# A change to a kernel

A Trainium2 kernel in raw Bass. Each change is traced through the code before it is run; then its result is given, and at the end why.

## The inputs

From the reference program:

~~~python
kernel_name = 'mk_seq_postln_d1_jaxref_r8_d9f477'
~~~

The reference program's inputs, by name, type and shape:

~~~text
L0_attn_u: float32 [4, 1024, 256]
L0_attn_W_in: float32 [1288, 256]
L0_attn_conv_w: float32 [768, 1, 4]
L0_attn_conv_b: float32 [768]
L0_attn_dt_bias: float32 [8]
L0_attn_A_log: float32 [8]
L0_attn_D: float32 [8]
L0_attn_norm_w: float32 [512]
L0_attn_W_out: float32 [256, 512]
L0_ffn_gate_w: float32 [16, 256]
L0_ffn_sgate_w: float32 [1, 256]
L0_ffn_w13: float32 [16, 352, 256]
L0_ffn_w2: float32 [16, 256, 176]
L0_ffn_shared_gate_up_w: float32 [1408, 256]
L0_ffn_shared_down_w: float32 [256, 704]
~~~

## The kernel

This version passes the check below. Parts that the changes do not touch are left out, as marked.

~~~python
from contextlib import ExitStack
import concourse.bass as bass
from concourse import mybir
F32 = mybir.dt.float32
I32 = mybir.dt.int32
U32 = mybir.dt.uint32
ALU = mybir.AluOpType
ACT = mybir.ActivationFunctionType
AX = mybir.AxisListType
P = 128
DM = 256
KD = DM // P
DI = 512
KI = DI // P
NS = 128
NH = 8
HD = DI // NH
CONV = DI + 2 * NS
NG = CONV // P
GB, GC = KI, KI + 1
TAPS = 4
HALO = TAPS - 1
PROJ = 2 * DI + 2 * NS + NH
BATCH, SEQ = 4, 1024
CH = SEQ // P
NC = BATCH * CH
BLK = 512
QB = BLK // P
NE = 16
TOPK = 4
FI = 176
HF = FI // 2
NSL = 704 // FI
REGION = NC * P + P
TILES = NC * TOPK + NE
RING = 4
XW = DM + 2 * TOPK + 1
TOKEN = XW - 1
EPS = 1e-5
RANK = DM
TOT = RANK + NE
START = 1
def met(count):
    return START + count
def primed(count):
    return 16 + count
def prime(pool, kept, sems):
    for j, s in enumerate(sems):
        pool.dma_start(kept.spare[j:j + 1, :], kept.padrow[0:1, 0:1]).then_inc(s, 16)
def start(nc, sems):
    with nc.Block() as block:
        @block.sync
        def _(sp):
            for s in sems:
                sp.sem_inc(s, START)
class Steps:
    def __init__(self, eng, sem, base=0):
        self.eng, self.sem, self.base, self.n = eng, sem, base, 0
    def done(self, ins, apart=False):
        self.n += 1
        ins.then_inc(self.sem, 1)
        self.eng.wait_ge(self.sem, self.base + self.n)
        if apart:
            waits_end(self.eng)
def waits_end(eng):
    eng.nop(nofuse=True)
class Kept:
    def __init__(self, x_rows, sums, spare, ident, ones, half, padrow, iota_e, reg0, place, w13, banks):
        self.x_rows, self.sums, self.spare = x_rows, sums, spare
        self.ident, self.ones, self.half, self.padrow, self.iota_e = ident, ones, half, padrow, iota_e
        self.reg0, self.place, self.w13, self.banks = reg0, place, w13, banks
def bc(ap, where, shape):
    return ap.unsqueeze(where).to_broadcast(shape)
def build(nc, uT, u, w_in, conv_w, conv_b, dt_bias, a_log, d_skip, norm_w, w_out, gate, up, down, out):
    with ExitStack() as whole:
        def keep(name, shape, dt=F32):
            return whole.enter_context(nc.sbuf_tensor(name, shape, dt))
        kept = Kept(
            x_rows=nc.dram_tensor("x_rows", (NE * REGION, XW), F32, kind="Internal").ap(),
            sums=[nc.dram_tensor(f"sums{j}", (NC * P + P, DM), F32, kind="Internal").ap() for j in range(2)],
            spare=nc.dram_tensor("spare", (2, 1), F32, kind="Internal").ap(),
            ident=keep("ident", [P, P]),
            ones=keep("ones", [P, P]),
# ... lines 84 to 89 left out
            banks=[whole.enter_context(nc.psum_tensor(f"bank{i}", [P, 512], F32)) for i in range(8)],
# ... lines 91 to 94 left out
def mamba(nc, kept, uT, u, w_in, conv_w, conv_b, dt_bias, a_log, d_skip, norm_w, w_out, gate, up, down):
    ident, ones, half, place = kept.ident, kept.ones, kept.half, kept.place
    PA, PX, PG, PD, PY, PO = kept.banks[0:2], kept.banks[2], kept.banks[3], kept.banks[4:6], kept.banks[6], kept.banks[7]
    with ExitStack() as ctx:
        def sb(name, shape, dt=F32):
            return ctx.enter_context(nc.sbuf_tensor(name, shape, dt))
        looped = []
        def sem(name):
            looped.append(once(name))
            return looped[-1]
        def once(name):
            return ctx.enter_context(nc.semaphore(name))
# ... lines 107 to 118 left out
        later = sb("later", [P, P])
        before = sb("before", [P, P])
# ... lines 121 to 133 left out
        E = sb("E", [P, NH, P])
        M = sb("M", [P, NH, P])
# ... lines 136 to 147 left out
        res = sb("res", [P, DM])
        bst = sb("bst", [P, 6])
        mv = sb("mv", [P, 2])
        vare = sb("vare", [P, 1])
        rstd = sb("rstd", [P, 1])
        x1 = sb("x1", [P, 2, XW])
        shs = sb("shs", [P, 2, DM])
        x1T = sb("x1T", [P, 2, KD, P])
        tok_p = sb("tok_p", [P, 1])
        lg = sb("lg", [P, NE + 1])
# ... lines 158 to 166 left out
        sg = sb("sg", [P, 2])
# ... lines 168 to 177 left out
        consts = once("consts")
        setup = once("setup")
        uT_in = [sem("uT_in0"), sem("uT_in1")]
        u_in = [sem("u_in0"), sem("u_in1")]
        scattered = [once("scattered0"), once("scattered1")]
        x1_out = [sem("x1_out0"), sem("x1_out1")]
        shs_out = [sem("shs_out0"), sem("shs_out1")]
        w13_in = once("w13_in")
        zeroed = once("zeroed")
        pa_made = sem("pa_made")
        raw_in = sem("raw_in")
        conv_made = sem("conv_made")
# ... lines 190 to 218 left out
        res_ready = sem("res_ready")
        var_ready = sem("var_ready")
        std_ready = sem("std_ready")
        x1_ready = sem("x1_ready")
# ... lines 223 to 233 left out
        hT_made = sem("hT_made")
        hT_ready = sem("hT_ready")
        dn_made = sem("dn_made")
        shs_ready = sem("shs_ready")
        dve_own = once("dve_own")
        pool_own = once("pool_own")
        LOADS = 14
        CONSTS = 9
        DVE_BASE, DVE_TURN = 1, 15 + 2 * NG * (TAPS - 1) + CH * (11 + 3) + (CH - 1) * 2
        POOL_BASE = 5
        POOL_TURN = 3 * CH
        def at(c, w=P):
            return slice(c * w, c * w + w)
        def heads(ap):
            return ap.rearrange("p (h d) -> p h d", h=NH)
        def over(ap):
            return bc(ap, 2, [P, NH, HD])
# ... lines 251 to 259 left out
        PA_TURN = len(plan)
        assert PA_TURN % 2 == 0
        kinds = {"raw": (raw_in, 2 * NG), "z": (zs_ready, CH), "up": (h_ready, CH * NSL)}
        def bank_of(key):
            return PA[use[key] % 2]
# ... lines 265 to 273 left out
        with nc.Block() as block:
            @block.sync
            def _(sp):
                for t, src in ((win, w_in), (cw, conv_w), (cb, conv_b), (dtb, dt_bias), (ah, a_log),
                               (dsk, d_skip), (nw, norm_w), (wout, w_out), (gw, gate), (sdn, down[:, NE:])):
                    sp.dma_start(t[:], src).then_inc(loaded, 16)
                for s in range(NSL):
                    sp.dma_start(sup[:, s], up[:, NE + s]).then_inc(loaded, 16)
                with sp.Fori(0, BATCH) as b:
                    for k in range(2):
                        sp.wait_ge(zs_ready, met(b * CH))
                        sp.dma_start(uTb[:, k], uT[:, :, bass.ds(b * SEQ + k * BLK, BLK)]).then_inc(uT_in[k], 16)
                    for c in range(CH + 1):
                        if c < CH:
                            sp.wait_ge(res_ready, met(b * CH + max(c - 1, 0)))
                            sp.dma_start(ut[:, c % 2], u[bass.ds(b * SEQ + c * P, P), :]).then_inc(u_in[c % 2], 16)
                        if c:
                            rows = bass.ds(b * SEQ + (c - 1) * P, P)
                            sp.wait_ge(x1_ready, met(b * CH + c))
                            sp.dma_start(kept.sums[0][rows, :], x1[:, (c - 1) % 2, 0:DM]).then_inc(x1_out[(c - 1) % 2], 16)
                            sp.wait_ge(shs_ready, met(b * CH + c))
                            sp.dma_start(kept.sums[1][rows, :], shs[:, (c - 1) % 2]).then_inc(shs_out[(c - 1) % 2], 16)
                    part = NE // BATCH * KD * 2 * FI
                    sp.dma_start(kept.w13[:, bass.ds(b * part, part)],
                                 up[:, bass.ds(b * (NE // BATCH), NE // BATCH)].rearrange("p e k n -> p (e k n)")).then_inc(w13_in, 16)
                sp.wait_ge(consts, CONSTS)
                for j in range(2):
                    sp.dma_start(kept.sums[j][NC * P:NC * P + P, :], kept.padrow[:, 0:DM]).then_inc(zeroed, 16)
                for j in range(2):
                    sp.wait_ge(x1_out[j], met(NC // 2 * 16))
                    sp.wait_ge(shs_out[j], met(NC // 2 * 16))
                sp.wait_ge(zeroed, 2 * 16)
                sp.wait_ge(w13_in, BATCH * 16)
            @block.gpsimd
            def _(pool):
                pool.memset(ident[:], 0.0).then_inc(pool_own, 1)
                pool.memset(incl[:], 1.0).then_inc(pool_own, 1)
                pool.memset(later[:], 1.0).then_inc(pool_own, 1)
# ... lines 312 to 315 left out
                pool.iota(kept.iota_e[:], [[1, NE]], base=0, channel_multiplier=0,
                          allow_small_or_imprecise_dtypes=True).then_inc(consts, 1)
                pool.iota(tok_p[:], [[0, 1]], base=0, channel_multiplier=1,
                          allow_small_or_imprecise_dtypes=True).then_inc(consts, 1)
                pool.wait_ge(pool_own, POOL_BASE)
                pool.iota(kept.padrow[:, TOKEN:XW].bitcast(I32), [[0, 1]], base=NC * P, channel_multiplier=1).then_inc(consts, 1)
                pool.affine_select(out=ident[:], in_=ident[:], compare_op=ALU.not_equal, fill=1.0, base=0,
                                   pattern=[[-1, P]], channel_multiplier=1).then_inc(consts, 1)
                pool.affine_select(out=incl[:], in_=incl[:], compare_op=ALU.is_ge, fill=0.0, base=0,
                                   pattern=[[1, P]], channel_multiplier=-1).then_inc(consts, 1)
                pool.affine_select(out=later[:], in_=later[:], compare_op=ALU.is_ge, fill=0.0, base=-1,
                                   pattern=[[-1, P]], channel_multiplier=1).then_inc(consts, 1)
# ... lines 328 to 372 left out
            def _(pe):
# ... lines 374 to 376 left out
                with pe.Fori(0, BATCH) as b:
# ... lines 378 to 396 left out
                    def slice_down(c, s):
                        pe.wait_ge(hT_ready, met((b * CH + c) * NSL + s + 1))
                        if s == 0:
                            pe.wait_ge(shs_ready, met(b * CH + c))
                        for j in range(2):
                            mm = pe.matmul(PO[:, 0:DM], hT[:, s % 2, j], sdn[:, s, j],
                                           start=s == 0 and j == 0, stop=s == NSL - 1 and j == 1)
                        if s == NSL - 1:
                            mm.then_inc(dn_made, 1)
# ... lines 406 to 510 left out
                    def wait_pa_made(key):
                        act.wait_ge(pa_made, met(b * PA_TURN + use[key] + 1))
# ... lines 513 to 519 left out
                    def conv_silu(k, g):
                        act.wait_ge(conv_made, met((b * 2 + k) * NG + g + 1))
                        act.activation(xc[:, k, g], xc[:, k, g], ACT.Silu).then_inc(xc_ready, 1)
# ... lines 523 to 597 left out
            def _(dve):
# ... lines 599 to 605 left out
                w.then_inc(setup, 1)
                dve.tensor_scalar(kept.reg0[:], kept.iota_e[:], float(REGION), None, ALU.mult)
                dve.tensor_scalar(place[:], kept.iota_e[:], float(REGION), None, ALU.mult).then_inc(setup, 1)
                for j in range(2):
                    w = dve.tensor_scalar(x1[:, j, TOKEN:XW].bitcast(I32), tok_p[:], float((j - 2) * P), None, ALU.add)
                w.then_inc(setup, 1)
                dve.wait_ge(setup, 5)
                with dve.Fori(0, BATCH) as b:
                    own = Steps(dve, dve_own, DVE_BASE + b * DVE_TURN)
                    def conv(k, g):
                        dve.wait_ge(raw_in, met((b * 2 + k) * NG + g + 1))
                        if g == 0:
                            dve.wait_ge(y_made, met(b * CH))
                            dve.wait_ge(g_made, met(b * CH))
                        x = xc[:, k, g]
                        own.done(dve.tensor_scalar(x, raw[:, k, g, 0:BLK], cw[:, g, 0:1], cb[:, g:g + 1], ALU.mult, ALU.add))
                        for j in range(1, TAPS):
                            ins = dve.scalar_tensor_tensor(x, raw[:, k, g, j:j + BLK], cw[:, g, j:j + 1], x, ALU.mult, ALU.add)
                            if j < TAPS - 1:
                                own.done(ins)
                        ins.then_inc(conv_made, 1)
# ... lines 627 to 684 left out
                    for c in range(CH + 1):
# ... lines 686 to 732 left out
                        if c < CH:
                            dve.wait_ge(std_ready, met(n + 1))
                            dve.wait_ge(scattered[c % 2], primed((b * (CH // 2) + c // 2) * 16 * TOPK))
                            dve.wait_ge(x1_out[c % 2], met((b * (CH // 2) + c // 2) * 16))
                            dve.tensor_scalar(x1[:, c % 2, 0:DM], res[:], mv[:, 0:1], rstd[:], ALU.subtract,
                                              ALU.mult).then_inc(x1_ready, 1)
                            own.done(dve.tensor_scalar(x1[:, c % 2, TOKEN:XW].bitcast(I32), x1[:, c % 2, TOKEN:XW].bitcast(I32),
                                                       float(2 * P), None, ALU.add))
                        if c:
                            dve.wait_ge(dn_made, met(n))
                            dve.wait_ge(shs_out[(c - 1) % 2], met((b * (CH // 2) + (c - 1) // 2) * 16))
                            dve.tensor_scalar(shs[:, (c - 1) % 2], PO[:, 0:DM], sg[:, 1:2], None, ALU.mult).then_inc(shs_ready, 1)
                        if c < QB - 1:
                            conv(1, 2 * c)
                            conv(1, 2 * c + 1)
                    assert own.n == DVE_TURN, own.n
                dve.wait_ge(scattered[0], primed(NC // 2 * TOPK * 16))
                dve.wait_ge(scattered[1], primed(NC // 2 * TOPK * 16))
def experts(nc, kept, down):
    pX, pU, pH, pO = (kept.banks[2 * j:2 * j + 2] for j in range(4))
    w13 = kept.w13
    with ExitStack() as ctx:
        def sb(name, shape, dt=F32):
            return ctx.enter_context(nc.sbuf_tensor(name, shape, dt))
        def sem(name):
            return ctx.enter_context(nc.semaphore(name))
# ... lines 759 to 771 left out
        expert = sb("expert", [P, TILES])
        jumped = sb("jumped", [P, TILES])
        row = sb("row", [P, TILES])
        used = sb("used", [P, TILES])
        table = sb("table", [P, 2, TILES], I32)
        xr = sb("xr", [P, RING, XW])
        hit = sb("hit", [P, RING, TOPK])
        weight = sb("weight", [P, RING])
        token = sb("token", [P, RING], I32)
        xT = sb("xT", [P, 2, KD, P])
        gs = sb("gse", [P, 2, FI])
        hb = sb("hbe", [P, 2, FI])
        hT = sb("hTe", [HF, 2, 2, P])
        yo = sb("yo", [P, 2, DM])
        w2_in = sem("w2_in")
        nums = sem("nums")
        own_sem = sem("layout_own")
        pads_ready = sem("pads_ready")
        padded = sem("padded")
        table_ready = sem("table_ready")
        x_in = [sem(f"x_in{j}") for j in range(RING)]
        picked = sem("picked")
# ... lines 794 to 799 left out
        hT_ready = sem("hT_ready_e")
        d_made = sem("d_made")
        yo_ready = sem("yo_ready")
        added = [sem("added0"), sem("added1")]
        LAYOUT = 12
        def turns(eng, step):
            for k in range(RING):
                step(k, k, 0, True)
            with eng.Fori(1, TILES // RING) as i:
                for k in range(RING):
                    step(RING * i + k, k, i, False)
        with nc.Block() as block:
            @block.sync
            def _(sp):
                for e in range(0, NE, 4):
                    sp.dma_start(w2[:, e * 2 * DM:(e + 4) * 2 * DM],
                                 down[:, e:e + 4].rearrange("p e k n -> p (e k n)")).then_inc(w2_in, 16)
                sp.wait_ge(table_ready, 2)
                sp.wait_ge(padded, NE * 16)
                def load(t, k, turn, first):
                    at_row = sp.value_load(table[0:1, 1, bass.ds(t, 1)], min_val=0, max_val=NE * REGION - P)
                    if not first:
                        sp.wait_ge(xT_made, t - RING + 1)
                        sp.wait_ge(picked, t - RING + 1)
                    sp.dma_start(xr[:, k], kept.x_rows[bass.ds(at_row, P), :]).then_inc(x_in[k], 16)
                turns(sp, load)
            @block.gpsimd
            def _(pool):
                pool.iota(row_i[:], [[0, 1]], base=0, channel_multiplier=1,
                          allow_small_or_imprecise_dtypes=True).then_inc(nums, 1)
                pool.iota(tile_no[:], [[1, TILES]], base=0, channel_multiplier=0,
                          allow_small_or_imprecise_dtypes=True).then_inc(nums, 1)
                pool.memset(ones_e[:], 1.0).then_inc(nums, 1)
                prime(pool, kept, added)
                pool.wait_ge(pads_ready, 1)
                for e in range(NE):
                    pool.indirect_dma_start(
                        kept.x_rows, bass.IndirectOffsetOnAxis(ap=padi[:, e:e + 1].bitcast(U32), axis=0),
                        kept.padrow[:], None).then_inc(padded, 16)
                def add(t, k, turn, first):
                    pool.wait_ge(yo_ready, t + 1)
                    waits_end(pool)
                    pool.indirect_dma_start(
                        kept.sums[k % 2], bass.IndirectOffsetOnAxis(ap=token[:, k:k + 1].bitcast(U32), axis=0),
                        yo[:, k % 2], None, compute_op=ALU.add).then_inc(added[k % 2], 16)
                turns(pool, add)
                pool.wait_ge(added[0], primed(TILES // 2 * 16))
                pool.wait_ge(added[1], primed(TILES // 2 * 16))
            @block.tensor
            def _(pe):
                pe.wait_ge(table_ready, 2)
                pe.wait_ge(w2_in, NE // 4 * 16)
                def expert_of(t):
                    return pe.value_load(table[0:1, 0, bass.ds(t, 1)], min_val=0, max_val=NE - 1)
# ... lines 854 to 902 left out
            def _(act):
                def copy_rows(t, k):
                    act.wait_ge(xT_made, t + 1)
                    act.copy(xT[:, k % 2].rearrange("p k t -> p (k t)"), pX[k % 2][:, 0:DM]).then_inc(xT_ready, 1)
                def copy_hidden(t, k, first=False):
                    act.wait_ge(hT_made, t + 1)
                    if not first:
                        act.wait_ge(d_made, t - 1)
                    act.copy(hT[:, k % 2].rearrange("p k t -> p (k t)"), pH[k % 2][0:HF, 0:2 * P]).then_inc(hT_ready, 1)
                def gate(t, k):
                    act.wait_ge(u_made, t + 1)
                    act.activation(gs[:, k % 2], pU[k % 2][:, 0:FI], ACT.Silu).then_inc(gs_ready, 1)
                copy_rows(0, 0)
                for k in range(RING):
                    if k >= 1:
                        copy_hidden(k - 1, k - 1, first=k < 3)
                    gate(k, k)
                    copy_rows(k + 1, (k + 1) % RING)
                def four(turn, last):
                    for k in range(RING):
                        t = RING * turn + k
                        copy_hidden(t - 1, (k - 1) % RING)
                        gate(t, k)
                        if not (last and k == RING - 1):
                            copy_rows(t + 1, (k + 1) % RING)
                with act.Fori(1, TILES // RING - 1) as turn:
                    four(turn, False)
                four(TILES // RING - 1, True)
                copy_hidden(TILES - 1, 3)
            @block.vector
            def _(dve):
                own = Steps(dve, own_sem)
                dve.wait_ge(nums, 3)
                own.done(dve.tensor_scalar(pad[:], kept.place[:], row_i[:], None, ALU.add))
                dve.tensor_copy(padi[:], pad[:]).then_inc(pads_ready, 1)
                own.done(dve.tensor_tensor(cnt[:], kept.place[:], kept.reg0[:], ALU.subtract))
                own.done(dve.tensor_scalar(cnti[:], cnt[:], float(P - 1), None, ALU.add))
                own.done(dve.tensor_scalar(cnti[:], cnti[:], 7, None, ALU.arith_shift_right))
                own.done(dve.tensor_copy(tiles[:], cnti[:]))
                own.done(dve.tensor_tensor_scan(ends[:], ones_e[:], tiles[:], 0.0, ALU.mult, ALU.add))
                own.done(dve.tensor_scalar(jump[:], tiles[:], -float(P), float(REGION), ALU.mult, ALU.add))
                own.done(dve.tensor_tensor(past[:], bc(tile_no[:], 2, [P, TILES, NE]), bc(ends[:], 1, [P, TILES, NE]), ALU.is_ge))
                own.done(dve.tensor_tensor(pastj[:], past[:], bc(jump[:], 1, [P, TILES, NE]), ALU.mult))
                dve.tensor_reduce(expert[:], past[:], AX.X, ALU.add)
                own.done(dve.tensor_reduce(jumped[:], pastj[:], AX.X, ALU.add))
                own.done(dve.scalar_tensor_tensor(row[:], tile_no[:], float(P), jumped[:], ALU.mult, ALU.add))
                own.done(dve.tensor_scalar(used[:], expert[:], float(NE), None, ALU.is_lt))
                dve.tensor_tensor(table[:, 0], expert[:], used[:], ALU.mult).then_inc(table_ready, 1)
                dve.tensor_tensor(table[:, 1], row[:], used[:], ALU.mult).then_inc(table_ready, 1)
                assert own.n == LAYOUT, own.n
                def pick(t, k, turn, n):
                    dve.wait_ge(x_in[k], turn * 16 + 16)
                    dve.tensor_tensor(hit[:, k], xr[:, k, DM + TOPK:DM + 2 * TOPK],
                                      expert[:, bass.ds(t, 1)].to_broadcast([P, TOPK]), ALU.is_equal).then_inc(own_sem, 1)
                    dve.wait_ge(own_sem, n + 1)
                    dve.tensor_tensor(hit[:, k], hit[:, k], xr[:, k, DM:DM + TOPK], ALU.mult).then_inc(own_sem, 1)
                    dve.tensor_copy(token[:, k:k + 1], xr[:, k, TOKEN:XW].bitcast(I32)).then_inc(picked, 1)
                    dve.wait_ge(own_sem, n + 2)
                    dve.tensor_reduce(weight[:, k:k + 1], hit[:, k], AX.X, ALU.add).then_inc(own_sem, 1)
                def emit(t, k, n, before=None):
                    dve.wait_ge(own_sem, n)
                    dve.wait_ge(d_made, t + 1)
                    if before is not None:
                        dve.wait_ge(added[k % 2], primed(before * 16))
                    dve.tensor_scalar(yo[:, k % 2], pO[k % 2][:, 0:DM], weight[:, k:k + 1], None,
                                      ALU.mult).then_inc(yo_ready, 1)
                def hide(t, k):
                    dve.wait_ge(gs_ready, t + 1)
                    dve.tensor_tensor(hb[:, k % 2], gs[:, k % 2], pU[k % 2][:, FI:2 * FI], ALU.mult).then_inc(h_ready, 1)
                for k in range(RING):
                    hide(k, k)
                    if k >= 2:
                        emit(k - 2, k - 2, LAYOUT + 3 * (k - 1))
                    pick(k, k, 0, LAYOUT + 3 * k)
                with dve.Fori(1, TILES // RING) as turn:
                    for k in range(RING):
                        t = RING * turn + k
                        hide(t, k)
                        emit(t - 2, (k - 2) % RING, LAYOUT + 3 * (t - 1), 2 * turn - 1 + k // 2)
                        pick(t, k, turn, LAYOUT + 3 * t)
                for k in (2, 3):
                    t = TILES - RING + k
                    emit(t, k, LAYOUT + 3 * (t + 1), TILES // 2 - 1)
def combine(nc, kept, out):
    TB = 4
    NB = NC // TB
    with ExitStack() as ctx:
        def sb(name, shape, dt=F32):
            return ctx.enter_context(nc.sbuf_tensor(name, shape, dt))
        def sem(name):
            return ctx.enter_context(nc.semaphore(name))
        parts = [sb(f"part{j}", [P, 4, TB * DM]) for j in range(2)]
        sm = sb("sm", [P, 2, TB * DM])
        bst = sb("bst_c", [P, 2, TB, 6])
        mv = sb("mv_c", [P, 2, TB, 2])
        vare = sb("vare_c", [P, 2, TB])
        rstd = sb("rstd_c", [P, 2, TB])
        shift = sb("shift", [P, 2, TB])
        res = sb("res_c", [P, 2, TB * DM])
        part_in = [sem(f"part_in{j}") for j in range(4)]
        sum_ready = sem("sum_ready")
        var_ready = sem("var_ready_c")
        std_ready = sem("std_ready_c")
        shift_ready = sem("shift_ready")
        res_ready = sem("res_ready_c")
        written = [sem("written0"), sem("written1")]
        own_sem = sem("combine_own")
        def block_rows(t, i):
            return t[i * TB * P:(i + 1) * TB * P, :].rearrange("(p j) d -> p (j d)", j=TB)
        with nc.Block() as block:
            @block.sync
            def _(sp):
                for i in range(NB):
                    if i >= 4:
                        sp.wait_ge(sum_ready, i - 3)
                    for j in range(2):
                        sp.dma_start(parts[j][:, i % 4], block_rows(kept.sums[j], i)).then_inc(part_in[i % 4], 16)
                for j in range(2):
                    sp.wait_ge(written[j], NB // 2 * 16)
            @block.gpsimd
            def _(pool):
                def root(i):
                    pool.wait_ge(var_ready, i + 1)
                    pool.tensor_tensor(rstd[:, i % 2], vare[:, i % 2], kept.half[:].to_broadcast([P, TB]),
                                       ALU.pow).then_inc(std_ready, 1)
                for i in range(NB):
                    pool.wait_ge(part_in[i % 4], (i // 4 + 1) * 32)
                    if i >= 2:
                        pool.wait_ge(res_ready, i - 1)
                    pool.tensor_tensor(sm[:, i % 2], parts[0][:, i % 4], parts[1][:, i % 4], ALU.add).then_inc(sum_ready, 1)
                    if i:
                        root(i - 1)
                root(NB - 1)
            @block.vector
            def _(dve):
                def finish(i):
                    dve.wait_ge(std_ready, i + 1)
                    dve.scalar_tensor_tensor(shift[:, i % 2], mv[:, i % 2, :, 0], -1.0, rstd[:, i % 2], ALU.mult,
                                             ALU.mult).then_inc(shift_ready, 1)
                for i in range(NB):
                    dve.wait_ge(sum_ready, i + 1)
                    for j in range(TB):
                        s = dve.bn_stats(bst[:, i % 2, j], sm[:, i % 2, j * DM:(j + 1) * DM])
                    s.then_inc(own_sem, 1)
                    if i:
                        finish(i - 1)
                    dve.wait_ge(own_sem, 2 * i + 1)
                    for j in range(TB):
                        s = dve.bn_aggr(mv[:, i % 2, j], bst[:, i % 2, j])
                    s.then_inc(own_sem, 1)
                    dve.wait_ge(own_sem, 2 * i + 2)
                    dve.tensor_scalar(vare[:, i % 2], mv[:, i % 2, :, 1], EPS, None, ALU.add).then_inc(var_ready, 1)
                finish(NB - 1)
            @block.scalar
            def _(act):
                for i in range(NB):
                    act.wait_ge(shift_ready, i + 1)
                    if i >= 2:
                        act.wait_ge(written[i % 2], i // 2 * 16)
                    for j in range(TB):
                        r = act.activation(res[:, i % 2, j * DM:(j + 1) * DM], sm[:, i % 2, j * DM:(j + 1) * DM],
                                           ACT.Identity, bias=shift[:, i % 2, j:j + 1], scale=rstd[:, i % 2, j:j + 1])
                    r.then_inc(res_ready, 1)
                    act.wait_ge(res_ready, i + 1)
                    act.dma_start(block_rows(out, i), res[:, i % 2]).then_inc(written[i % 2], 16)
def kernel(**inputs):
    import numpy as np
    from concourse import bacc
    from concourse.bass_utils import run_bass_kernel_spmd
    a = {k: np.asarray(v) for k, v in inputs.items()}
    def halves(w, p):
        return w.T.reshape(w.shape[1] // p, p, w.shape[0]).transpose(1, 0, 2)
# ... lines 1075 to 1097 left out
    args = [nc.dram_tensor(k, v.shape, F32, kind="ExternalInput").ap() for k, v in arrays.items()]
    out = nc.dram_tensor("out_dram", (tokens, DM), F32, kind="ExternalOutput").ap()
# ... lines 1100 to 1103 left out
~~~

## The check

Each version is built for the chip and then run in the instruction-level simulator with its race detector on. The run must end, and the outputs must be finite and agree with the reference within bounds. A version can fail by a data race, a semaphore race, a deadlock, NaN or inf, wrong values, a read of memory that it has not written, or a refusal by the build. The simulator fills memory that was never written with NaN and refuses most reads of bytes that still belong to an earlier tile.

## Change 1, to the kernel above

~~~diff
--- before.py
+++ after.py
@@ -34,8 +34,9 @@
 REGION = NC * P + P
 TILES = NC * TOPK + NE
 RING = 4
-XW = DM + 2 * TOPK + 1
-TOKEN = XW - 1
+YROW = DM + 2 * TOPK
+ODD = YROW + 1
+XW = ODD + 1
 EPS = 1e-5
 RANK = DM
 TOT = RANK + NE
@@ -65,8 +66,8 @@
 def waits_end(eng):
     eng.nop(nofuse=True)
 class Kept:
-    def __init__(self, x_rows, sums, spare, ident, ones, half, padrow, iota_e, reg0, place, w13, banks):
-        self.x_rows, self.sums, self.spare = x_rows, sums, spare
+    def __init__(self, x_rows, y_rows, base, spare, ident, ones, half, padrow, iota_e, reg0, place, w13, banks):
+        self.x_rows, self.y_rows, self.base, self.spare = x_rows, y_rows, base, spare
         self.ident, self.ones, self.half, self.padrow, self.iota_e = ident, ones, half, padrow, iota_e
         self.reg0, self.place, self.w13, self.banks = reg0, place, w13, banks
 def bc(ap, where, shape):
@@ -76,8 +77,9 @@
         def keep(name, shape, dt=F32):
             return whole.enter_context(nc.sbuf_tensor(name, shape, dt))
         kept = Kept(
-            x_rows=nc.dram_tensor("x_rows", (NE * REGION, XW), F32, kind="Internal").ap(),
-            sums=[nc.dram_tensor(f"sums{j}", (NC * P + P, DM), F32, kind="Internal").ap() for j in range(2)],
+            x_rows=nc.dram_tensor("x_rows", (NE * REGION + P, XW), F32, kind="Internal").ap(),
+            y_rows=nc.dram_tensor("y_rows", (NC * P * TOPK + 2 * P, DM), F32, kind="Internal").ap(),
+            base=nc.dram_tensor("base", (NC * P, DM), F32, kind="Internal").ap(),
             spare=nc.dram_tensor("spare", (2, 1), F32, kind="Internal").ap(),
             ident=keep("ident", [P, P]),
             ones=keep("ones", [P, P]),
@@ -151,7 +153,7 @@
         vare = sb("vare", [P, 1])
         rstd = sb("rstd", [P, 1])
         x1 = sb("x1", [P, 2, XW])
-        shs = sb("shs", [P, 2, DM])
+        acc = sb("acc", [P, 2, DM])
         x1T = sb("x1T", [P, 2, KD, P])
         tok_p = sb("tok_p", [P, 1])
         lg = sb("lg", [P, NE + 1])
@@ -180,10 +182,9 @@
         uT_in = [sem("uT_in0"), sem("uT_in1")]
         u_in = [sem("u_in0"), sem("u_in1")]
         scattered = [once("scattered0"), once("scattered1")]
-        x1_out = [sem("x1_out0"), sem("x1_out1")]
-        shs_out = [sem("shs_out0"), sem("shs_out1")]
+        acc_out = [sem("acc_out0"), sem("acc_out1")]
         w13_in = once("w13_in")
-        zeroed = once("zeroed")
+        padded = once("padded_end")
         pa_made = sem("pa_made")
         raw_in = sem("raw_in")
         conv_made = sem("conv_made")
@@ -234,11 +235,11 @@
         hT_made = sem("hT_made")
         hT_ready = sem("hT_ready")
         dn_made = sem("dn_made")
-        shs_ready = sem("shs_ready")
+        acc_ready = sem("acc_ready")
         dve_own = once("dve_own")
         pool_own = once("pool_own")
         LOADS = 14
-        CONSTS = 9
+        CONSTS = 11
         DVE_BASE, DVE_TURN = 1, 15 + 2 * NG * (TAPS - 1) + CH * (11 + 3) + (CH - 1) * 2
         POOL_BASE = 5
         POOL_TURN = 3 * CH
@@ -288,21 +289,17 @@
                             sp.wait_ge(res_ready, met(b * CH + max(c - 1, 0)))
                             sp.dma_start(ut[:, c % 2], u[bass.ds(b * SEQ + c * P, P), :]).then_inc(u_in[c % 2], 16)
                         if c:
-                            rows = bass.ds(b * SEQ + (c - 1) * P, P)
-                            sp.wait_ge(x1_ready, met(b * CH + c))
-                            sp.dma_start(kept.sums[0][rows, :], x1[:, (c - 1) % 2, 0:DM]).then_inc(x1_out[(c - 1) % 2], 16)
-                            sp.wait_ge(shs_ready, met(b * CH + c))
-                            sp.dma_start(kept.sums[1][rows, :], shs[:, (c - 1) % 2]).then_inc(shs_out[(c - 1) % 2], 16)
+                            sp.wait_ge(acc_ready, met(b * CH + c))
+                            sp.dma_start(kept.base[bass.ds(b * SEQ + (c - 1) * P, P), :],
+                                         acc[:, (c - 1) % 2]).then_inc(acc_out[(c - 1) % 2], 16)
                     part = NE // BATCH * KD * 2 * FI
                     sp.dma_start(kept.w13[:, bass.ds(b * part, part)],
                                  up[:, bass.ds(b * (NE // BATCH), NE // BATCH)].rearrange("p e k n -> p (e k n)")).then_inc(w13_in, 16)
                 sp.wait_ge(consts, CONSTS)
+                sp.dma_start(kept.x_rows[NE * REGION:NE * REGION + P, :], kept.padrow[:]).then_inc(padded, 16)
                 for j in range(2):
-                    sp.dma_start(kept.sums[j][NC * P:NC * P + P, :], kept.padrow[:, 0:DM]).then_inc(zeroed, 16)
-                for j in range(2):
-                    sp.wait_ge(x1_out[j], met(NC // 2 * 16))
-                    sp.wait_ge(shs_out[j], met(NC // 2 * 16))
-                sp.wait_ge(zeroed, 2 * 16)
+                    sp.wait_ge(acc_out[j], met(NC // 2 * 16))
+                sp.wait_ge(padded, 16)
                 sp.wait_ge(w13_in, BATCH * 16)
             @block.gpsimd
             def _(pool):
@@ -318,7 +315,10 @@
                 pool.iota(tok_p[:], [[0, 1]], base=0, channel_multiplier=1,
                           allow_small_or_imprecise_dtypes=True).then_inc(consts, 1)
                 pool.wait_ge(pool_own, POOL_BASE)
-                pool.iota(kept.padrow[:, TOKEN:XW].bitcast(I32), [[0, 1]], base=NC * P, channel_multiplier=1).then_inc(consts, 1)
+                pool.memset(kept.padrow[:, ODD:XW], float(P)).then_inc(consts, 1)
+                pool.memset(kept.padrow[:, DM + TOPK:DM + 2 * TOPK], -1.0).then_inc(consts, 1)
+                pool.iota(kept.padrow[:, YROW:ODD], [[0, 1]], base=NC * P * TOPK, channel_multiplier=1,
+                          allow_small_or_imprecise_dtypes=True).then_inc(consts, 1)
                 pool.affine_select(out=ident[:], in_=ident[:], compare_op=ALU.not_equal, fill=1.0, base=0,
                                    pattern=[[-1, P]], channel_multiplier=1).then_inc(consts, 1)
                 pool.affine_select(out=incl[:], in_=incl[:], compare_op=ALU.is_ge, fill=0.0, base=0,
@@ -397,7 +397,7 @@
                     def slice_down(c, s):
                         pe.wait_ge(hT_ready, met((b * CH + c) * NSL + s + 1))
                         if s == 0:
-                            pe.wait_ge(shs_ready, met(b * CH + c))
+                            pe.wait_ge(acc_ready, met(b * CH + c))
                         for j in range(2):
                             mm = pe.matmul(PO[:, 0:DM], hT[:, s % 2, j], sdn[:, s, j],
                                            start=s == 0 and j == 0, stop=s == NSL - 1 and j == 1)
@@ -606,8 +606,9 @@
                 w.then_inc(setup, 1)
                 dve.tensor_scalar(kept.reg0[:], kept.iota_e[:], float(REGION), None, ALU.mult)
                 dve.tensor_scalar(place[:], kept.iota_e[:], float(REGION), None, ALU.mult).then_inc(setup, 1)
+                dve.memset(x1[:, :, ODD:XW], 0.0)
                 for j in range(2):
-                    w = dve.tensor_scalar(x1[:, j, TOKEN:XW].bitcast(I32), tok_p[:], float((j - 2) * P), None, ALU.add)
+                    w = dve.tensor_scalar(x1[:, j, YROW:ODD], tok_p[:], float(TOPK), float((j - 2) * P * TOPK), ALU.mult, ALU.add)
                 w.then_inc(setup, 1)
                 dve.wait_ge(setup, 5)
                 with dve.Fori(0, BATCH) as b:
@@ -733,15 +734,16 @@
                         if c < CH:
                             dve.wait_ge(std_ready, met(n + 1))
                             dve.wait_ge(scattered[c % 2], primed((b * (CH // 2) + c // 2) * 16 * TOPK))
-                            dve.wait_ge(x1_out[c % 2], met((b * (CH // 2) + c // 2) * 16))
                             dve.tensor_scalar(x1[:, c % 2, 0:DM], res[:], mv[:, 0:1], rstd[:], ALU.subtract,
                                               ALU.mult).then_inc(x1_ready, 1)
-                            own.done(dve.tensor_scalar(x1[:, c % 2, TOKEN:XW].bitcast(I32), x1[:, c % 2, TOKEN:XW].bitcast(I32),
-                                                       float(2 * P), None, ALU.add))
+                            own.done(dve.tensor_scalar(x1[:, c % 2, YROW:ODD], x1[:, c % 2, YROW:ODD],
+                                                       float(2 * P * TOPK), None, ALU.add))
                         if c:
                             dve.wait_ge(dn_made, met(n))
-                            dve.wait_ge(shs_out[(c - 1) % 2], met((b * (CH // 2) + (c - 1) // 2) * 16))
-                            dve.tensor_scalar(shs[:, (c - 1) % 2], PO[:, 0:DM], sg[:, 1:2], None, ALU.mult).then_inc(shs_ready, 1)
+                            dve.wait_ge(x1_ready, met(n))
+                            dve.wait_ge(acc_out[(c - 1) % 2], met((b * (CH // 2) + (c - 1) // 2) * 16))
+                            dve.scalar_tensor_tensor(acc[:, (c - 1) % 2], PO[:, 0:DM], sg[:, 1:2], x1[:, (c - 1) % 2, 0:DM],
+                                                     ALU.mult, ALU.add).then_inc(acc_ready, 1)
                         if c < QB - 1:
                             conv(1, 2 * c)
                             conv(1, 2 * c + 1)
@@ -772,12 +774,13 @@
         expert = sb("expert", [P, TILES])
         jumped = sb("jumped", [P, TILES])
         row = sb("row", [P, TILES])
-        used = sb("used", [P, TILES])
         table = sb("table", [P, 2, TILES], I32)
         xr = sb("xr", [P, RING, XW])
         hit = sb("hit", [P, RING, TOPK])
-        weight = sb("weight", [P, RING])
-        token = sb("token", [P, RING], I32)
+        nth = sb("nth", [P, TOPK])
+        pair = sb("pair", [P, RING, 2, TOPK])
+        chosen = sb("chosen", [P, RING, 2])
+        y_row = sb("y_row", [P, RING], I32)
         xT = sb("xT", [P, 2, KD, P])
         gs = sb("gse", [P, 2, FI])
         hb = sb("hbe", [P, 2, FI])
@@ -800,8 +803,8 @@
         hT_ready = sem("hT_ready_e")
         d_made = sem("d_made")
         yo_ready = sem("yo_ready")
-        added = [sem("added0"), sem("added1")]
-        LAYOUT = 12
+        scattered = [sem("scattered0_e"), sem("scattered1_e")]
+        LAYOUT = 11
         def turns(eng, step):
             for k in range(RING):
                 step(k, k, 0, True)
@@ -817,7 +820,7 @@
                 sp.wait_ge(table_ready, 2)
                 sp.wait_ge(padded, NE * 16)
                 def load(t, k, turn, first):
-                    at_row = sp.value_load(table[0:1, 1, bass.ds(t, 1)], min_val=0, max_val=NE * REGION - P)
+                    at_row = sp.value_load(table[0:1, 1, bass.ds(t, 1)], min_val=0, max_val=NE * REGION)
                     if not first:
                         sp.wait_ge(xT_made, t - RING + 1)
                         sp.wait_ge(picked, t - RING + 1)
@@ -830,21 +833,23 @@
                 pool.iota(tile_no[:], [[1, TILES]], base=0, channel_multiplier=0,
                           allow_small_or_imprecise_dtypes=True).then_inc(nums, 1)
                 pool.memset(ones_e[:], 1.0).then_inc(nums, 1)
-                prime(pool, kept, added)
+                pool.iota(nth[:], [[1, TOPK]], base=0, channel_multiplier=0,
+                          allow_small_or_imprecise_dtypes=True).then_inc(nums, 1)
+                prime(pool, kept, scattered)
                 pool.wait_ge(pads_ready, 1)
                 for e in range(NE):
                     pool.indirect_dma_start(
                         kept.x_rows, bass.IndirectOffsetOnAxis(ap=padi[:, e:e + 1].bitcast(U32), axis=0),
                         kept.padrow[:], None).then_inc(padded, 16)
-                def add(t, k, turn, first):
+                def scatter(t, k, turn, first):
                     pool.wait_ge(yo_ready, t + 1)
                     waits_end(pool)
                     pool.indirect_dma_start(
-                        kept.sums[k % 2], bass.IndirectOffsetOnAxis(ap=token[:, k:k + 1].bitcast(U32), axis=0),
-                        yo[:, k % 2], None, compute_op=ALU.add).then_inc(added[k % 2], 16)
-                turns(pool, add)
-                pool.wait_ge(added[0], primed(TILES // 2 * 16))
-                pool.wait_ge(added[1], primed(TILES // 2 * 16))
+                        kept.y_rows, bass.IndirectOffsetOnAxis(ap=y_row[:, k:k + 1].bitcast(U32), axis=0),
+                        yo[:, k % 2], None).then_inc(scattered[k % 2], 16)
+                turns(pool, scatter)
+                pool.wait_ge(scattered[0], primed(TILES // 2 * 16))
+                pool.wait_ge(scattered[1], primed(TILES // 2 * 16))
             @block.tensor
             def _(pe):
                 pe.wait_ge(table_ready, 2)
@@ -932,7 +937,7 @@
             @block.vector
             def _(dve):
                 own = Steps(dve, own_sem)
-                dve.wait_ge(nums, 3)
+                dve.wait_ge(nums, 4)
                 own.done(dve.tensor_scalar(pad[:], kept.place[:], row_i[:], None, ALU.add))
                 dve.tensor_copy(padi[:], pad[:]).then_inc(pads_ready, 1)
                 own.done(dve.tensor_tensor(cnt[:], kept.place[:], kept.reg0[:], ALU.subtract))
@@ -946,25 +951,30 @@
                 dve.tensor_reduce(expert[:], past[:], AX.X, ALU.add)
                 own.done(dve.tensor_reduce(jumped[:], pastj[:], AX.X, ALU.add))
                 own.done(dve.scalar_tensor_tensor(row[:], tile_no[:], float(P), jumped[:], ALU.mult, ALU.add))
-                own.done(dve.tensor_scalar(used[:], expert[:], float(NE), None, ALU.is_lt))
-                dve.tensor_tensor(table[:, 0], expert[:], used[:], ALU.mult).then_inc(table_ready, 1)
-                dve.tensor_tensor(table[:, 1], row[:], used[:], ALU.mult).then_inc(table_ready, 1)
+                dve.tensor_scalar(table[:, 0], expert[:], float(NE - 1), None, ALU.min).then_inc(table_ready, 1)
+                dve.tensor_scalar(table[:, 1], row[:], float(NE * REGION), None, ALU.min).then_inc(table_ready, 1)
                 assert own.n == LAYOUT, own.n
                 def pick(t, k, turn, n):
                     dve.wait_ge(x_in[k], turn * 16 + 16)
                     dve.tensor_tensor(hit[:, k], xr[:, k, DM + TOPK:DM + 2 * TOPK],
                                       expert[:, bass.ds(t, 1)].to_broadcast([P, TOPK]), ALU.is_equal).then_inc(own_sem, 1)
                     dve.wait_ge(own_sem, n + 1)
-                    dve.tensor_tensor(hit[:, k], hit[:, k], xr[:, k, DM:DM + TOPK], ALU.mult).then_inc(own_sem, 1)
-                    dve.tensor_copy(token[:, k:k + 1], xr[:, k, TOKEN:XW].bitcast(I32)).then_inc(picked, 1)
+                    dve.tensor_tensor(pair[:, k, 0], hit[:, k], xr[:, k, DM:DM + TOPK], ALU.mult)
+                    dve.tensor_tensor(pair[:, k, 1], hit[:, k], nth[:], ALU.mult).then_inc(own_sem, 1)
                     dve.wait_ge(own_sem, n + 2)
-                    dve.tensor_reduce(weight[:, k:k + 1], hit[:, k], AX.X, ALU.add).then_inc(own_sem, 1)
+                    dve.tensor_reduce(chosen[:, k], pair[:, k], AX.X, ALU.add).then_inc(own_sem, 1)
+                def place_row(k):
+                    if k % 2 == 0:
+                        dve.tensor_tensor(y_row[:, k:k + 1], xr[:, k, YROW:ODD], chosen[:, k, 1:2], ALU.add).then_inc(picked, 1)
+                    else:
+                        dve.scalar_tensor_tensor(y_row[:, k:k + 1], xr[:, k, YROW:ODD], chosen[:, k, 1:2], xr[:, k, ODD:XW],
+                                                 ALU.add, ALU.add).then_inc(picked, 1)
                 def emit(t, k, n, before=None):
                     dve.wait_ge(own_sem, n)
                     dve.wait_ge(d_made, t + 1)
                     if before is not None:
-                        dve.wait_ge(added[k % 2], primed(before * 16))
-                    dve.tensor_scalar(yo[:, k % 2], pO[k % 2][:, 0:DM], weight[:, k:k + 1], None,
+                        dve.wait_ge(scattered[k % 2], primed(before * 16))
+                    dve.tensor_scalar(yo[:, k % 2], pO[k % 2][:, 0:DM], chosen[:, k, 0:1], None,
                                       ALU.mult).then_inc(yo_ready, 1)
                 def hide(t, k):
                     dve.wait_ge(gs_ready, t + 1)
@@ -974,12 +984,16 @@
                     if k >= 2:
                         emit(k - 2, k - 2, LAYOUT + 3 * (k - 1))
                     pick(k, k, 0, LAYOUT + 3 * k)
+                    dve.wait_ge(own_sem, LAYOUT + 3 * (k + 1))
+                    place_row(k)
                 with dve.Fori(1, TILES // RING) as turn:
                     for k in range(RING):
                         t = RING * turn + k
                         hide(t, k)
                         emit(t - 2, (k - 2) % RING, LAYOUT + 3 * (t - 1), 2 * turn - 1 + k // 2)
                         pick(t, k, turn, LAYOUT + 3 * t)
+                        dve.wait_ge(own_sem, LAYOUT + 3 * (t + 1))
+                        place_row(k)
                 for k in (2, 3):
                     t = TILES - RING + k
                     emit(t, k, LAYOUT + 3 * (t + 1), TILES // 2 - 1)
@@ -991,68 +1005,84 @@
             return ctx.enter_context(nc.sbuf_tensor(name, shape, dt))
         def sem(name):
             return ctx.enter_context(nc.semaphore(name))
-        parts = [sb(f"part{j}", [P, 4, TB * DM]) for j in range(2)]
-        sm = sb("sm", [P, 2, TB * DM])
+        IN = 3
+        ys = sb("ys", [P, IN, TB, TOPK, DM])
+        xb = sb("xb", [P, IN, TB, DM])
+        sm = sb("sm", [P, 2, TB, DM])
         bst = sb("bst_c", [P, 2, TB, 6])
         mv = sb("mv_c", [P, 2, TB, 2])
         vare = sb("vare_c", [P, 2, TB])
         rstd = sb("rstd_c", [P, 2, TB])
         shift = sb("shift", [P, 2, TB])
-        res = sb("res_c", [P, 2, TB * DM])
-        part_in = [sem(f"part_in{j}") for j in range(4)]
+        res = sb("res_c", [P, 2, TB, DM])
+        ys_in = [sem(f"ys_in{j}") for j in range(IN)]
+        xb_in = [sem(f"xb_in{j}") for j in range(IN)]
+        pairs_ready = sem("pairs_ready")
+        four_ready = sem("four_ready")
         sum_ready = sem("sum_ready")
+        stats_ready = sem("stats_ready")
         var_ready = sem("var_ready_c")
         std_ready = sem("std_ready_c")
         shift_ready = sem("shift_ready")
         res_ready = sem("res_ready_c")
         written = [sem("written0"), sem("written1")]
-        own_sem = sem("combine_own")
-        def block_rows(t, i):
-            return t[i * TB * P:(i + 1) * TB * P, :].rearrange("(p j) d -> p (j d)", j=TB)
+        def block_rows(t, i, each):
+            n = TB * P * each
+            return t[i * n:(i + 1) * n, :].rearrange("(p j) d -> p j d", p=P)
         with nc.Block() as block:
             @block.sync
             def _(sp):
                 for i in range(NB):
-                    if i >= 4:
-                        sp.wait_ge(sum_ready, i - 3)
-                    for j in range(2):
-                        sp.dma_start(parts[j][:, i % 4], block_rows(kept.sums[j], i)).then_inc(part_in[i % 4], 16)
+                    if i >= IN:
+                        sp.wait_ge(sum_ready, i - IN + 1)
+                    sp.dma_start(ys[:, i % IN].rearrange("p t k d -> p (t k) d"),
+                                 block_rows(kept.y_rows, i, TOPK)).then_inc(ys_in[i % IN], 16)
+                    sp.dma_start(xb[:, i % IN], block_rows(kept.base, i, 1)).then_inc(xb_in[i % IN], 16)
                 for j in range(2):
                     sp.wait_ge(written[j], NB // 2 * 16)
+            @block.vector
+            def _(dve):
+                def add_four(i):
+                    y = ys[:, i % IN]
+                    dve.wait_ge(ys_in[i % IN], (i // IN + 1) * 16)
+                    dve.tensor_tensor(y[:, :, 0:2], y[:, :, 0:2], y[:, :, 2:4], ALU.add).then_inc(pairs_ready, 1)
+                    dve.wait_ge(pairs_ready, i + 1)
+                    dve.tensor_tensor(y[:, :, 0], y[:, :, 0], y[:, :, 1], ALU.add).then_inc(four_ready, 1)
+                def stats(i):
+                    dve.wait_ge(sum_ready, i + 1)
+                    for j in range(TB):
+                        s = dve.bn_stats(bst[:, i % 2, j], sm[:, i % 2, j])
+                    s.then_inc(stats_ready, 1)
+                    dve.wait_ge(stats_ready, 2 * i + 1)
+                    for j in range(TB):
+                        s = dve.bn_aggr(mv[:, i % 2, j], bst[:, i % 2, j])
+                    s.then_inc(stats_ready, 1)
+                    dve.wait_ge(stats_ready, 2 * i + 2)
+                    dve.tensor_scalar(vare[:, i % 2], mv[:, i % 2, :, 1], EPS, None, ALU.add).then_inc(var_ready, 1)
+                def finish(i):
+                    dve.wait_ge(std_ready, i + 1)
+                    if i >= 2:
+                        dve.wait_ge(res_ready, i - 1)
+                    dve.scalar_tensor_tensor(shift[:, i % 2], mv[:, i % 2, :, 0], -1.0, rstd[:, i % 2], ALU.mult,
+                                             ALU.mult).then_inc(shift_ready, 1)
+                for i in range(NB):
+                    add_four(i)
+                    if i:
+                        stats(i - 1)
+                        finish(i - 1)
+                stats(NB - 1)
+                finish(NB - 1)
             @block.gpsimd
             def _(pool):
-                def root(i):
+                for i in range(NB):
+                    pool.wait_ge(four_ready, i + 1)
+                    pool.wait_ge(xb_in[i % IN], (i // IN + 1) * 16)
+                    if i >= 2:
+                        pool.wait_ge(res_ready, i - 1)
+                    pool.tensor_tensor(sm[:, i % 2], ys[:, i % IN, :, 0], xb[:, i % IN], ALU.add).then_inc(sum_ready, 1)
                     pool.wait_ge(var_ready, i + 1)
                     pool.tensor_tensor(rstd[:, i % 2], vare[:, i % 2], kept.half[:].to_broadcast([P, TB]),
                                        ALU.pow).then_inc(std_ready, 1)
-                for i in range(NB):
-                    pool.wait_ge(part_in[i % 4], (i // 4 + 1) * 32)
-                    if i >= 2:
-                        pool.wait_ge(res_ready, i - 1)
-                    pool.tensor_tensor(sm[:, i % 2], parts[0][:, i % 4], parts[1][:, i % 4], ALU.add).then_inc(sum_ready, 1)
-                    if i:
-                        root(i - 1)
-                root(NB - 1)
-            @block.vector
-            def _(dve):
-                def finish(i):
-                    dve.wait_ge(std_ready, i + 1)
-                    dve.scalar_tensor_tensor(shift[:, i % 2], mv[:, i % 2, :, 0], -1.0, rstd[:, i % 2], ALU.mult,
-                                             ALU.mult).then_inc(shift_ready, 1)
-                for i in range(NB):
-                    dve.wait_ge(sum_ready, i + 1)
-                    for j in range(TB):
-                        s = dve.bn_stats(bst[:, i % 2, j], sm[:, i % 2, j * DM:(j + 1) * DM])
-                    s.then_inc(own_sem, 1)
-                    if i:
-                        finish(i - 1)
-                    dve.wait_ge(own_sem, 2 * i + 1)
-                    for j in range(TB):
-                        s = dve.bn_aggr(mv[:, i % 2, j], bst[:, i % 2, j])
-                    s.then_inc(own_sem, 1)
-                    dve.wait_ge(own_sem, 2 * i + 2)
-                    dve.tensor_scalar(vare[:, i % 2], mv[:, i % 2, :, 1], EPS, None, ALU.add).then_inc(var_ready, 1)
-                finish(NB - 1)
             @block.scalar
             def _(act):
                 for i in range(NB):
@@ -1060,11 +1090,11 @@
                     if i >= 2:
                         act.wait_ge(written[i % 2], i // 2 * 16)
                     for j in range(TB):
-                        r = act.activation(res[:, i % 2, j * DM:(j + 1) * DM], sm[:, i % 2, j * DM:(j + 1) * DM],
-                                           ACT.Identity, bias=shift[:, i % 2, j:j + 1], scale=rstd[:, i % 2, j:j + 1])
+                        r = act.activation(res[:, i % 2, j], sm[:, i % 2, j], ACT.Identity, bias=shift[:, i % 2, j:j + 1],
+                                           scale=rstd[:, i % 2, j:j + 1])
                     r.then_inc(res_ready, 1)
                     act.wait_ge(res_ready, i + 1)
-                    act.dma_start(block_rows(out, i), res[:, i % 2]).then_inc(written[i % 2], 16)
+                    act.dma_start(block_rows(out, i, 1), res[:, i % 2]).then_inc(written[i % 2], 16)
 def kernel(**inputs):
     import numpy as np
     from concourse import bacc
~~~

### Trace

1. The diff, in order.
- Constants: `YROW` = 264, `ODD` = 265, `XW` = 266.
- `Kept` and `build`: `sums` gives way to `y_rows` (16384 + 256 rows) and `base` (4096 rows); `x_rows` gains 128 rows at 67584.
- Mamba buffers and semaphores: `acc`, `acc_out`, `acc_ready` and `padded_end` replace the `shs`, `x1_out` and `zeroed` names; `CONSTS` becomes 11.
- Mamba sync: one DMA of `acc` to `base`, and `padrow` to the new tail of `x_rows`.
- Mamba gpsimd: three writes into `padrow` instead of one.
- Mamba PE: the wait is renamed.
- Mamba vector: `memset` of `ODD`, a float row number in `YROW`, `acc` formed from `PO` and `x1`.
- Experts: `used` goes; `nth`, `pair`, `chosen`, `y_row` come; plain scatter to `y_rows`; `LAYOUT` = 11.
- Combine: rewritten with `ys`, `xb`, new semaphores and engine order.

2. Constants of `consts`. One `padrow` iota became two memsets and one iota, each with `.then_inc(consts, 1)`: 9 - 1 + 3 = 11. All three come after `pool.wait_ge(pool_own, POOL_BASE)`, so they follow the five early Pool writes. The full clear of `padrow` is presumably among the left-out lines; the new writes cover disjoint columns. The sync DMA of `padrow` sits behind `sp.wait_ge(consts, CONSTS)`.

3. Row numbers in `x1`. Setup writes 4p + (j-2)*512: -1024 + 4p for slot 0 and -512 + 4p for slot 1. Chunk 0 adds 1024 and gets 4p; chunk 1 gets 512 + 4p; chunk 2 gets 1024 + 4p; chunk 31 gets 15872 + 4p. That is 4 × token, exact in fp32. `setup` still gets one increment from that loop, so `wait_ge(setup, 5)` holds. The memset of `ODD` touches other bytes and lies before the signalled instruction on the same strict FIFO queue.

4. Removed waits: `x1_out` went with the DMA that read `x1`. Can the next write of an `x1` slot now overtake a reader? The scatter is still covered by `scattered[c % 2]`. The new reader is the `acc` instruction at trip c, on the same engine as the write at trip c+1, with `own.done` waits and others between. Closed.

5. The read of `x1` in `acc`. The Trainium skill's VectorE page warns that a same-engine read after write needs a semaphore. `dve.wait_ge(x1_ready, met(n))` provides it: with the neighbouring waits taking n as b*CH + c, the write at trip c-1 brings the count to met(n). At c = 8 no new write occurs, and the count is exactly met(b*8 + 8), so there is no hang. Operands: one PSUM tensor, one SBUF tensor, one pointer scalar; legal.

6. `acc` slots. For c-1 = 2, b = 0 the wait is met(16), the first drain of slot 0. The last wait in sync is met(256) for 16 drains per slot. `PO` reuse is held by `acc_ready`, one increment per chunk. `acc` = gated shared output + `x1`, which replaces both old sums. `own.done` calls in this part stay equal in number, so the `DVE_TURN` assertion is unaffected.

7. Experts layout. The `own.done` calls are pad, cnt, cnti, cnti, tiles, ends, jump, past, pastj, jumped, row: 11 = `LAYOUT`. For a tile past the end, `jumped` = 67584 - 128*total, so `row` >= 67584 and the minimum is 67584; the load reads rows 67584 to 67711, the last rows of `x_rows`, written before the `padded` wait in mamba. `expert` = 16 becomes 15 in the table but stays 16 in the comparison.

8. Pad rows. Index columns are -1, so `hit` is 0, weight 0 and slot 0. Even tiles go to 16384 + p, odd ones to 16512 + p; the highest row is 16639 of 16640. Pads in one tile carry distinct p, so the warning against repeated indices within one scatter is respected.

9. Do two scatters write the same pad rows unordered? Neighbouring tiles differ in parity, hence in rows. Tiles of equal parity: `emit` of tile t-2 waits `primed((2*turn - 1 + k//2) * 16)`. At turn 1, k = 0 that is tile 2 after one even scatter; k = 3 gives tile 5 after two odd ones; the tail waits `TILES // 2 - 1`. Thus scatter t ends before `yo` for t+2 is made, and `yo_ready` gates the next scatter. Real token rows are unique by token and slot. Ordered.

10. `pick` and `place_row`. `hit` is waited at n+1, both `pair` products at n+2 (the first precedes the signalled second), `chosen` at n+3 through `LAYOUT + 3 * (t + 1)`. `nth` is covered by `nums` 4. `picked` now rises after the last `xr` read, so reload at t+4 is safe. `y_row` slot k is rewritten at t+4, after `emit(t+2)` saw the scatter of t finished; it is read for t only after a later VectorE `yo_ready`.

11. Coverage of `y_rows`. Combine reads 8 × 2048 = 16384 rows. Each token has four index slots, each matching one tile, giving rows 4*token + 0..3, provided the left-out ranking gives four distinct experts. Block i, partition p, entry 4t + k is row 2048i + 16p + 4t + k, token 512i + 4p + t; `base` and `out` use the same token order. Writes are complete by the final `scattered` waits, `base` by `acc_out`.

12. Combine loads. At i = 3 sync waits `sum_ready` 1, the sum of block 0, whose Pool instruction followed `four_ready` 1. So slot 0 is free of both VectorE and Pool. At i = 7 it waits 5, block 4, slot 1. Only one DMA is outstanding per `ys_in` or `xb_in` semaphore; the last waits are 48 for slots 0 and 1, 32 for slot 2.

13. Combine hazards. Pairs add is in place on identical addresses, then `pairs_ready` i+1. `stats(i)` uses 2i+1 and 2i+2, increments in that order. `sm` and `rstd` slots wait for `res_ready` i-1 on Pool; `shift` the same on VectorE. `vare` is rewritten in `stats(i)` after `finish(i-2)` saw `std_ready` i-1.

14. Cycle? Pool at i waits `var_ready` i+1, given by `stats(i)`, which follows `add_four(i+1)`. That needs load i+1, needing `sum_ready` i-1, already given. `res_ready` i-1 needs `shift_ready` i-1 from `finish(i-2)`, earlier on VectorE. At i = 7 the closing `stats(7)` serves Pool. No cycle.

15. Space: `ys` takes 49152 bytes per partition, `xb` 12288, `sm` and `res` 8192 each, with `w13` kept at 45056: far below about 208 KiB. Names new to combine and experts cannot be compared with the left-out declarations.

16. Forecast: no printed line yields a fault. The riskiest new access is the plain scatter of pads into shared rows of `y_rows`; the parity column `ODD` and `dve.wait_ge(scattered[k % 2], primed(before * 16))` close it. A pass is expected, with residual doubt over left-out ranking and names.

Verdict before the run: it passes the check (chance of passing: 83 in 100).

### Result

The version passed the check.

## Why change 1 passed

A near version failed with a data race:

~~~text
RaceCondition: Single-core race (core 0)
WRITE(y_rows) without proper synchronization with prior op WRITE(y_rows) that updates scattered0_e to 1120, but this WRITE only waited on scattered0_e >= 1104. Both are SDMA packets (numbered per (queue, engine) ring, over the whole run, in the order their producers registered them): prior is packet #284 on SWDGE queue 0 (qPoolDynamic) engine 14; current is packet #285 on SWDGE queue 0 (qPoolDynamic) engine 0: different SDMA engines of one queue, and nothing but a waited semaphore orders packets across engines. Remedy: wait the earlier DMA's semaphore before issuing the later one, or keep ever [cut]
[cut]
~~~

From that version to this one (the hunks that bear on the fault; 7 others are left out):

~~~diff
--- before.py
+++ after.py
@@ -35,6 +35,7 @@
 TILES = NC * TOPK + NE
 RING = 4
-XW = DM + 2 * TOPK + 1
-YROW = XW - 1
+YROW = DM + 2 * TOPK
+ODD = YROW + 1
+XW = ODD + 1
 EPS = 1e-5
 RANK = DM
@@ -78,5 +79,5 @@
         kept = Kept(
             x_rows=nc.dram_tensor("x_rows", (NE * REGION + P, XW), F32, kind="Internal").ap(),
-            y_rows=nc.dram_tensor("y_rows", (NC * P * TOPK + P, DM), F32, kind="Internal").ap(),
+            y_rows=nc.dram_tensor("y_rows", (NC * P * TOPK + 2 * P, DM), F32, kind="Internal").ap(),
             base=nc.dram_tensor("base", (NC * P, DM), F32, kind="Internal").ap(),
             spare=nc.dram_tensor("spare", (2, 1), F32, kind="Internal").ap(),
@@ -315,6 +316,7 @@
                           allow_small_or_imprecise_dtypes=True).then_inc(consts, 1)
                 pool.wait_ge(pool_own, POOL_BASE)
+                pool.memset(kept.padrow[:, ODD:XW], float(P)).then_inc(consts, 1)
                 pool.memset(kept.padrow[:, DM + TOPK:DM + 2 * TOPK], -1.0).then_inc(consts, 1)
-                pool.iota(kept.padrow[:, YROW:XW], [[0, 1]], base=NC * P * TOPK, channel_multiplier=1,
+                pool.iota(kept.padrow[:, YROW:ODD], [[0, 1]], base=NC * P * TOPK, channel_multiplier=1,
                           allow_small_or_imprecise_dtypes=True).then_inc(consts, 1)
                 pool.affine_select(out=ident[:], in_=ident[:], compare_op=ALU.not_equal, fill=1.0, base=0,
@@ -605,6 +607,7 @@
                 dve.tensor_scalar(kept.reg0[:], kept.iota_e[:], float(REGION), None, ALU.mult)
                 dve.tensor_scalar(place[:], kept.iota_e[:], float(REGION), None, ALU.mult).then_inc(setup, 1)
+                dve.memset(x1[:, :, ODD:XW], 0.0)
                 for j in range(2):
-                    w = dve.tensor_scalar(x1[:, j, YROW:XW], tok_p[:], float(TOPK), float((j - 2) * P * TOPK), ALU.mult, ALU.add)
+                    w = dve.tensor_scalar(x1[:, j, YROW:ODD], tok_p[:], float(TOPK), float((j - 2) * P * TOPK), ALU.mult, ALU.add)
                 w.then_inc(setup, 1)
                 dve.wait_ge(setup, 5)
@@ -962,5 +965,9 @@
                     dve.tensor_reduce(chosen[:, k], pair[:, k], AX.X, ALU.add).then_inc(own_sem, 1)
                 def place_row(k):
-                    dve.tensor_tensor(y_row[:, k:k + 1], xr[:, k, YROW:XW], chosen[:, k, 1:2], ALU.add).then_inc(picked, 1)
+                    if k % 2 == 0:
+                        dve.tensor_tensor(y_row[:, k:k + 1], xr[:, k, YROW:ODD], chosen[:, k, 1:2], ALU.add).then_inc(picked, 1)
+                    else:
+                        dve.scalar_tensor_tensor(y_row[:, k:k + 1], xr[:, k, YROW:ODD], chosen[:, k, 1:2], xr[:, k, ODD:XW],
+                                                 ALU.add, ALU.add).then_inc(picked, 1)
                 def emit(t, k, n, before=None):
                     dve.wait_ge(own_sem, n)
~~~

The riskiest place is the plain scatter of pad rows, which every part-filled or empty tile sends to spare rows of `y_rows`. `emit` directly orders scatters of equal parity, through `dve.wait_ge(scattered[k % 2], primed(before * 16))`; neighbouring tiles have no such wait.

The near version gave all pads rows 16384 + p. Its message fits that: the prior write takes `scattered0_e` to 1120 = 16 + 69 × 16, the 69th even scatter, tile 136. The later write had only the 1104 that `emit` waited for before tile 136 (16 + 68 × 16). It is likely the scatter of tile 137; the message does not name tiles.

Here `y_rows` has `2 * P` spare rows, `pool.memset(kept.padrow[:, ODD:XW], float(P))` marks pads, `dve.memset(x1[:, :, ODD:XW], 0.0)` marks real tokens, and the odd branch of `place_row` adds `xr[:, k, ODD:XW]`. Even tiles hit 16384 to 16511, odd tiles 16512 to 16639.

The deciding rule, from the message and from the Trainium skill's DMA page: DMA packets on different SDMA engines of one queue are unordered, and only a waited completion semaphore orders them. Combine reads rows below 16384 only, so the near version's overlap would touch rows nobody reads; not run on a chip.

The trace in hindsight. The forecast was right. Steps 8 and 9 decided it: step 8 separates odd from even pad rows, and step 9 shows that scatters of equal parity wait for one another, one after `before` = 1 for tile 2 and two for tile 5, up to 71 at the tail. Step 2 guessed that left-out lines clear `padrow`, step 5 took `n` from neighbouring waits, step 11 assumed that the left-out ranking gives four distinct experts, and step 15 could not see the left-out declarations. The simulator's pass settles these doubts for the check's inputs.

To carry over. When an accumulating scatter becomes a plain scatter with dummy rows, check that every pair of scatters that can be in flight together writes different rows, dummy rows included, because separate semaphores per parity, waited for as here, leave the scatters of neighbouring tiles unordered.
